# A change to a kernel

A Trainium2 kernel in raw Bass. Each change is traced through the code before it is run; then its result is given, and at the end why.

## The inputs

From the reference program:

~~~python
kernel_name = 'mk_xattn_ffn_d1_seqx_r4_d5b3d6'
~~~

The reference program's inputs, by name, type and shape:

~~~text
x: float32 [4, 512, 256]
ctx_1024: float32 [4, 512, 256]
L0_xattn_wq: float32 [256, 256]
L0_xattn_wk: float32 [256, 256]
L0_xattn_wv: float32 [256, 256]
L0_xattn_wo: float32 [256, 256]
L0_ffn_w1: float32 [4, 256, 1024]
L0_ffn_b1: float32 [4, 1024]
L0_ffn_w2: float32 [4, 1024, 256]
L0_ffn_b2: float32 [4, 256]
L0_ffn_wr: float32 [256, 4]
L0_ffn_br: float32 [4]
~~~

## The kernel

This version passes the check below. Parts that the changes do not touch are left out, as marked.

~~~python
import concourse.bass as bass
from concourse import mybir
from contextlib import ExitStack
F32 = mybir.dt.float32
F32R = mybir.dt.float32r
I32 = mybir.dt.int32
U32 = mybir.dt.uint32
ACT = mybir.ActivationFunctionType
ALU = mybir.AluOpType
X = mybir.AxisListType.X
P = 128
B, L, D = 4, 512, 256
# ... lines 13 to 17 left out
H, E = 1024, 4
HC = H // P
# ... lines 20 to 40 left out
def xattn_ffn_kernel(nc, x, ctx_in, wq, wk, wv, wo, w1, b1, w2, b2, wr, br, consts, out):
    with ExitStack() as stack:
        at = [16512]
        def place(name, shape, dt=F32):
            n = 4
            for s in shape[1:]:
                n *= s
            t = nc.alloc_sbuf_tensor_at(name, shape, dt, offset=at[0])
            at[0] += (n + 31) // 32 * 32
            return t
# ... lines 51 to 59 left out
        w2hi = place("w2hi", [P, E, HC, D], F32R)
        w2lo = place("w2lo", [P, E, HC, D], F32R)
        b1t = place("b1t", [P, E, HC])
# ... lines 63 to 83 left out
        pick = place("pick", [P, 2, NI, E])
        posf = place("positions_f", [P, 2, NI])
        pos = place("positions", [P, B, 2, NI], I32)
        den = place("den", [P, 2, NI])
        gate = place("gate", [P, NI])
        gsplit = place("gate_split", [P, 2, NI, E])
        scr = place("scratch_row", [1, 6, E + 1])
        counts = place("counts", [1, E])
        scri = place("scratch_int", [1, 2, E], I32)
        ge = place("tile_ge", [1, E, NT])
        gd = place("tile_gd", [1, E, NT])
        tbf = place("table_f", [1, 3, NT])
        blank = place("blank_row", [P, 1, ROW])
        b1c = place("b1_tile", [P, 2, HC])
        idt = place("tokens_tile", [P, 2, NS, 1], I32)
        gt = place("gates_tile", [P, 2, NS, 1])
        meta = place("rows_meta", [P, 2, NS, ROW - D])
        phases = at[0]
        wq_s = place("wq_s", [P, DC, D])
        wk_s = place("wk_s", [P, DC, D])
        spec = place("spectra", [P, 2, DC, L])
        ks = place("k_spectrum", [P, 2, 2, D])
        prods = place("products", [P, 2, 4, D])
        fx = place("folded_x", [P, NI, D])
        fc = place("folded_ctx", [P, NI, D])
        xn = place("x_ring", [P, 2, NI, D])
        fct = place("folding_ctx", [P, 2, D])
        cross = place("cross_spectrum", [P, 2, 2, D])
        evens = place("even_part", [P, DC, TS])
        cs = place("ctx_ring", [P, 2, NI, D])
        cwo = place("ctx_wo", [P, DC, 2, D])
        vwo = place("value_wo", [P, DC, 2, D])
        mixt = place("mix_t", [P, DC, P])
        wv_s = place("wv_s", [P, DC, D])
        wo_s = place("wo_s", [P, DC, D])
        b1rows = place("b1rows", [E * HC, P])
        w2stage = place("w2_stage", [P, 2, 2, D])
        stats = place("stats", [P, NI, 6])
        mv = place("mean_var", [P, NI, 2])
        rstd = place("rstd", [P, NI, 1])
        vare = place("var_eps", [P, NI, 1])
        nmr = place("neg_mean_rstd", [P, NI, 1])
        top = place("top_values", [P, DC, 8])
        topi = place("top_lags", [P, DC, 8], U32)
        ntop = place("neg_max", [P, DC, 1])
        lag = place("lag_mod", [P, 2, DC, 8], I32)
        ex6 = place("exp6", [P, DC, 8])
        sum6 = place("sum6", [P, 2, DC, 1])
        hit = place("hits", [P, DC, KTOP, DH])
        mix16 = place("mix16", [P, DC, DH])
        mix = place("mix", [P, DC, P])
        gam = place("gelu_b1", [P, E * HC])
        gamhi = place("gelu_b1_hi", [P, E * HC], F32R)
        gamlo = place("gelu_b1_lo", [P, E * HC], F32R)
        xs = place("residual_ring", [P, 2, NI, D])
        corr = place("corr", [P, DC, L])
        xt2 = nc.alloc_sbuf_tensor_at("xhat_t", [P, DC, L], F32, offset=at[0] - DC * L * 4)
        start_pay = at[0]
        pay = place("rows_ring", [P, 2, NI, ROW])
        end_a = at[0]
        start_xs1 = start_pay - DC * L * 4 - NI * D * 4
        at[0] = phases
        w1hi = place("w1hi", [P, 2, DC, H], F32R)
        w1lo = place("w1lo", [P, 2, DC, H], F32R)
        xhi = place("xhat_hi", [P, 2, DC, TS], F32R)
        xlo = place("xhat_lo", [P, 2, DC, TS], F32R)
        xg = place("rows_in", [P, 2, NS, ROW])
        kb = place("row_shift", [P, E, D])
        hs = place("hidden", [P, HC, TS])
        hhi = place("hidden_hi", [P, 2, HC, TS], F32R)
        end_hhi = at[0]
        hlo = place("hidden_lo", [P, 2, HC, TS], F32R)
        assert at[0] - HC * TS * 4 <= start_xs1 and at[0] <= start_pay
        yk = place("y_shifted", [P, NS, D])
        yg = place("y_gated", [P, 2, NS, D])
        assert at[0] - NS * D * 4 <= start_pay + NI * ROW * 4
        end_b = at[0]
        at[0] = end_hhi - HC * TS * 4
        ck = place("gelu_b1_w2", [P, E, D])
        assert at[0] <= end_hhi
        assert max(end_a, end_b) <= nc.sbuf_usable_end
        ps = stack.enter_context(nc.psum_tensor("banks", [P, 8, L], F32))
        SPEC, KEV, QEV, KOD, INV = 0, 2, 3, 4, 6
        ATT, LOG = 4, 2
        XT, HB, YB = 0, 1, 5
        CB, XH, LOGL = (3, 6), (5, 7), 7
        def log_bank(b):
            return LOGL if b == B - 1 else LOG
        s_cst, s_wqk, s_wvo, s_wr, s_b1, s_b2, s_w1 = [sem(n) for n in
            ("rest_of_constants_in", "wq_wk_in", "wv_wo_in", "wr_br_in", "b1_in", "b2_in", "w1_in")]
# ... lines 174 to 177 left out
        s_cin = [sem(f"ctx_in{i}") for i in range(2)]
        s_dfull, s_dfree = sem("bank01_full"), sem("bank01_free")
        s_b1x, s_b1t = sem("b1_transposed"), sem("b1_copied")
        s_mv, s_rstd, s_xn, s_fx, s_fc = [sem(n) for n in ("x_stats", "x_rstd", "x_normed", "x_folded", "ctx_folded")]
# ... lines 182 to 184 left out
        s_cwo, s_cwoc, s_vwo, s_vwoc, s_mt, s_mtc, s_att, s_x1 = [sem(n) for n in
# ... lines 186 to 189 left out
        s_chosen, s_pre, s_rank, s_route, s_table = [sem(n) for n in
            ("chosen_ready", "prefix_ready", "prefix_read", "route_ready", "table_ready")]
        s_scat = [sem(f"scattered{i}") for i in range(2)]
        s_xtl, s_xtlc, s_cka = sem("last_xhat_transposed"), sem("last_xhat_t_copied"), sem("first_c_read")
# ... lines 194 to 204 left out
        uses = [("front", b, k) for b in range(2) for k in range(4)]
        for b in range(B):
            if b:
                uses += [("xhat", b - 1, k) for k in range(2)]
            if b + 2 < B:
                uses += [("front", b + 2, k) for k in range(4)]
        use_of = {u: n for n, u in enumerate(uses)}
        NUSE = len(uses)
        KF = HC // 2
# ... lines 214 to 223 left out
        def _(sp):
# ... lines 225 to 233 left out
            def load_ctx(b):
                if b >= 2:
                    sp.wait_ge(s_fc, b - 1)
                    sp.wait_ge(s_cwo, 2 * (b - 1))
                sp.dma_start(cs[:, b % 2, :, :], ctx_in[b].rearrange("(i p) d -> p i d", p=P)).then_inc(s_cin[b % 2], 16)
# ... lines 239 to 258 left out
            def x1_out(b):
                sp.wait_ge(s_x1, b + 1)
# ... lines 261 to 277 left out
            sp.wait_ge(s_fc, B)
# ... lines 279 to 297 left out
        def _(pool):
# ... lines 299 to 313 left out
            def fold_ctx(b):
                pool.wait_ge(s_cin[b % 2], 16 * (b // 2 + 1))
                if b:
                    pool.wait_ge(s_dfull, use_of["front", b - 1, 1] + 1)
                c = cs[:, b % 2, :, :]
                step(nc.gpsimd.tensor_tensor(fct[:, :, :], c[:, 0:2, :], c[:, 2:4, :], ALU.add))
                nc.gpsimd.tensor_tensor(fc[:, 2:4, :], c[:, 0:2, :], c[:, 2:4, :], ALU.subtract)
                nc.gpsimd.tensor_tensor(fc[:, 0, :], fct[:, 0, :], fct[:, 1, :], ALU.add)
                step(nc.gpsimd.tensor_tensor(fc[:, 1, :], fct[:, 0, :], fct[:, 1, :], ALU.subtract))
                nc.gpsimd.memset(mhalf[:, :, :], -0.5).then_inc(s_fc, 1)
# ... lines 324 to 338 left out
                r = b % 2
                pool.wait_ge(s_route, b + 1)
                pool.wait_ge(s_xhat, b + 1)
                for k in choices:
                    for i in range(NI):
                        pool.indirect_dma_start(
                            out=rows[:, :], out_offset=bass.IndirectOffsetOnAxis(ap=pos[:, b, k, i:i + 1], axis=0),
                            in_=pay[:, r, i, :], in_offset=None, bounds_check=ROWS - 1,
                            oob_is_err=True).then_inc(s_scat[r], 16)
            def split_w1(t, r, first=False):
                if first and t == 0:
                    pool.wait_ge(s_table, 1)
                e = pool.value_load(table[0:1, 0, bass.ds(t, 1)], min_val=0, max_val=E - 1)
                pool.wait_ge(s_w1hi, 2 * t + 2)
                if not first:
                    pool.wait_ge(s_h, HC * (t - 1))
                for c in range(DC):
                    nc.gpsimd.tensor_tensor(w1lo[:, r, c, :], w1raw[:, bass.ds(e, 1), c, :].rearrange("p a h -> p (a h)"),
                                            w1hi[:, r, c, :].bitcast(F32), ALU.subtract).then_inc(s_w1lo, 1)
            step(nc.gpsimd.memset(mhalf[:, :, :], -0.5))
            step(nc.gpsimd.memset(hold[:, :], 0.0))
            rsqrt(0, mv, vare, rstd, nmr, s_mv, s_rstd, s_xn)
            load_w1(0)
            rsqrt(1, mv, vare, rstd, nmr, s_mv, s_rstd, s_xn)
            fold_ctx(1)
            load_w1(1)
            step(nc.gpsimd.memset(blank[:, :, :], 0.0))
            nc.gpsimd.memset(blank[:, :, D:D + 1].bitcast(I32), NOBODY).then_inc(s_blank, 1)
            nc.gpsimd.memset(sofar[:, 0, :], 0.0).then_inc(s_blank, 1)
            pool.wait_ge(s_cst, 16)
            cross_spectrum(0)
            for b in range(B):
                if b + 1 < B:
# ... lines 372 to 378 stand in the diff
                    scatter(b - 1, (0,))
                rsqrt(b, mv2, vare2, rstd2, nmr2, s_mv2, s_rstd2, s_xhat)
                if 0 < b < B - 1:
                    scatter(b - 1)
            last_token = pool.to_reg(N - 1)
            def add_rows(t, r, first=False):
                pool.wait_ge(s_meta, 2 * t + 2)
                if not first:
                    pool.wait_ge(s_hold, t)
                    pool.wait_ge(s_add, 32 * t)
                for s in range(NS):
                    pool.wait_ge(s_yk, 2 * t + s + 1)
                    nc.gpsimd.tensor_tensor(yg[:, r, s, :], yk[:, s, :], gt[:, r, s, :].broadcast_to((P, D)),
                                            ALU.mult).then_inc(s_yg, 1)
                pool.wait_ge(s_yg, 2 * t + 2)
                nc.gpsimd.tensor_tensor(hold[:, 1:2], hold[:, 0:1], hold[:, 0:1], ALU.add).then_inc(s_hold, 1)
                for s in range(NS):
                    pool.indirect_dma_start(
                        out=out_rows, out_offset=bass.IndirectOffsetOnAxis(ap=idt[:, r, s, :], axis=0),
                        in_=yg[:, r, s, :], in_offset=None, bounds_check=last_token, oob_is_err=False,
                        compute_op=ALU.add).then_inc(s_add, 16)
            def tile(t, r, turn, edge=None):
                if edge != "last":
                    split_w1(t + 1, 1 - r, edge == "first")
                if edge != "first":
                    add_rows(t - 1, 1 - r, edge == "second")
            split_w1(1, 1, True)
            scatter(B - 2, (1,))
            split_w1(2, 0)
            split_w1(3, 1)
            scatter(B - 1)
            pool.wait_ge(s_scat[0], 16 * 2 * NI * (B // 2))
            pool.wait_ge(s_x1out, 16 * B)
# ... lines 412 to 422 left out
        def _(act):
# ... lines 424 to 431 left out
            def from_bank(use, dst):
                act.wait_ge(s_dfull, use + 1)
                nc_act(dst, ps[:, SPEC + use % 2, :], ACT.Copy).then_inc(s_dfree, 1)
            def front(b, src):
                if b:
                    act.wait_ge(s_kq, 4 * b)
                for k in (2 * src, 2 * src + 1):
                    from_bank(use_of["front", b, k], spec[:, k // 2, k % 2, :])
# ... lines 440 to 443 left out
            def split_w2(k):
                if k + 1 < 4 * E:
                    if k:
                        act.wait_ge(s_w2, k)
                    load_w2(k + 1)
                act.wait_ge(s_w2in[k % 2], 16 * (k // 2 + 1))
                e, h = k // 4, 2 * (k % 4)
                nc_act(w2hi[:, e, h:h + 2, :], w2stage[:, k % 2, :, :], ACT.Copy).then_inc(s_w2hi, 1)
# ... lines 452 to 488 left out
            def copy_xhat(b):
# ... lines 490 to 499 left out
                for k in range(2):
                    from_bank(use_of["xhat", b, k], xt2[:, k, :])
# ... lines 502 to 504 left out
            def split_w1(t, r, first=False):
                e = act.value_load(table[0:1, 0, bass.ds(t, 1)], min_val=0, max_val=E - 1)
                if not first:
                    act.wait_ge(s_h, HC * (t - 1))
                    act.wait_ge(s_w1lo, 2 * t - 2)
                    act.wait_ge(s_gelu, HC * (t - 1))
# ... lines 511 to 514 left out
            def split_x(t, r, first=False):
                act.wait_ge(s_tr, t + 1)
                if not first:
                    act.wait_ge(s_h, HC * (t - 1))
                nc_act(xhi[:, r, :, :], ps[:, XT, :], ACT.Copy).then_inc(s_xhi, 1)
            def gelus(t, r, first=False, hs_=range(HC)):
                act.wait_ge(s_b1c, t + 1)
                for h in hs_:
                    act.wait_ge(s_h, HC * t + 2 * (h // 2) + 2)
# ... lines 524 to 526 left out
                           bias=b1c[:, r, h:h + 1]).then_inc(s_gelu, 1)
            def tile(t, r, turn, edge=None):
                if edge != "last":
                    split_x(t + 1, 1 - r)
                    split_w1(t + 1, 1 - r)
                gelus(t, r)
            load_w2(0)
            norm_x(0)
            front(0, 0)
            front(0, 1)
            norm_x(1)
            copy_k(0)
            front(1, 0)
            front(1, 1)
            act.wait_ge(s_b1x, 1)
            nc_act(b1t[:, :, :], ps[:, INV + 1, 0:E * HC], ACT.Copy).then_inc(s_b1t, 1)
            evens_copy(0)
            exp_top(0)
            for b in range(B):
                if b + 1 < B:
                    copy_k(b + 1)
                split_w2(4 * b)
                if b:
                    copy_xhat(b - 1)
                else:
                    act.wait_ge(s_b1t, 1)
                    nc_act(gam[:, :], b1t[:, :, :], ACT.Gelu).then_inc(s_gam, 1)
                    act.wait_ge(s_gam, 1)
                    nc_act(gamhi[:, :], gam[:, :], ACT.Copy).then_inc(s_gamhi, 1)
                copy_ctx_wo(b)
                split_w2(4 * b + 1)
                if b == B - 1:
                    act.wait_ge(s_w1, 16 * E)
                    act.wait_ge(s_table, 1)
# ... lines 561 to 576 stand in the diff
                    evens_copy(b + 1, (0,))
                    front(b + 2, 0)
                    front(b + 2, 1)
                    evens_copy(b + 1, (1,))
                elif b + 1 < B:
                    evens_copy(b + 1)
                if b < B - 1:
                    norm_x1(b)
                    exp_top(b + 1)
# ... lines 586 to 591 stand in the diff
            act.wait_ge(s_w2, 4 * E)
            gelus(0, 0, True, range(0, HC - 2))
            copy_xhat(B - 1)
            gelus(0, 0, True, range(HC - 2, HC))
            split_x(1, 1, True)
            split_w1(2, 0)
            split_x(2, 0)
            gelus(1, 1)
            exp_gap(B - 1)
            split_w1(3, 1)
            split_x(3, 1)
            gelus(2, 0)
            tile(3, 1, 1)
            act.wait_ge(s_table, 2)
            in_pairs(act, tile, 4, NT - 2)
            tile(NT - 1, (NT - 1) % 2, (NT - 1) // 2, "last")
        @block.vector
        def _(dve):
            v = nc.vector
            n = [0]
            def step(ins):
                ins.then_inc(s_dve, 1)
                n[0] += 1
                dve.wait_ge(s_dve, n[0])
            def moments(b, src, st, m, read, done):
                if b:
                    dve.wait_ge(read, b)
                for i in range(NI):
                    last = v.bn_stats(st[:, i, :], src[:, i, :])
                step(last)
# ... lines 622 to 630 stand in the diff
                v.tensor_tensor(fc[:, 1, :], corr[:, 0, 0:D], corr[:, 1, 0:D], ALU.subtract).then_inc(s_fc, 1)
            def stats_x(b):
                dve.wait_ge(s_xin[b % 2], 16 * (b // 2 + 1))
                moments(b, xn[:, b % 2, :, :], stats, mv, s_rstd, s_mv)
            def fold_x(b):
                dve.wait_ge(s_xn, b + 1)
                if b:
                    dve.wait_ge(s_dfull, use_of["front", b - 1, 3] + 1)
                a = xn[:, b % 2, :, :]
                step(v.tensor_tensor(fx[:, 2:4, :], a[:, 0:2, :], a[:, 2:4, :], ALU.subtract))
                step(v.tensor_tensor(a[:, 0:2, :], a[:, 0:2, :], a[:, 2:4, :], ALU.add))
                v.tensor_tensor(fx[:, 0, :], a[:, 0, :], a[:, 1, :], ALU.add)
                v.tensor_tensor(fx[:, 1, :], a[:, 0, :], a[:, 1, :], ALU.subtract).then_inc(s_fx, 1)
            def split_w2(k):
                dve.wait_ge(s_w2hi, k + 1)
                e, h = k // 4, 2 * (k % 4)
                v.tensor_tensor(w2lo[:, e, h:h + 2, :], w2stage[:, k % 2, :, :], w2hi[:, e, h:h + 2, :].bitcast(F32),
                                ALU.subtract).then_inc(s_w2, 1)
            def products(b):
                for eo in range(2):
                    dve.wait_ge(s_kq, 4 * b + 2 * eo + 2)
                    dve.wait_ge(s_kev, 2 * b + eo + 1)
                    if b:
                        dve.wait_ge(s_cross, 2 * b - 1 + eo)
                    q = ps[:, QEV + 2 * eo, :].rearrange("p (r c) -> p r c", r=2)
                    v.tensor_tensor(prods[:, eo, 0:2, :], q, ks[:, eo, :, :], ALU.mult)
                    v.tensor_tensor(prods[:, eo, 2:4, :], q, ks[:, eo, ::-1, :], ALU.mult).then_inc(s_prod, 1)
            def top_lags(b):
                if b >= 2:
                    dve.wait_ge(s_log, b - 1)
                for c in range(DC):
                    dve.wait_ge(s_even, 2 * b + c + 1)
                    odd = ps[:, INV + c, TS:2 * TS]
                    v.tensor_tensor(corr[:, c, 0:TS], evens[:, c, :], odd, ALU.add)
                    v.tensor_tensor(corr[:, c, TS:L], evens[:, c, :], odd, ALU.subtract).then_inc(s_corr, 1)
                for c in range(DC):
                    dve.wait_ge(s_corr, 2 * b + c + 1)
                    last = v.max(top[:, c, :], corr[:, c, :])
                step(last)
                v.tensor_scalar(ntop[:, :, :], top[:, :, 0:1], -1.0, None, ALU.mult).then_inc(s_ntop, 1)
                for c in range(DC):
                    last = v.max_index(topi[:, c, :], top[:, c, :], corr[:, c, :])
                step(last)
                step(v.tensor_scalar(lag[:, 0, :, :], topi[:, :, :], -1.0, const("LAG0"), ALU.mult, ALU.add))
                step(v.tensor_scalar(lag[:, 1, :, :], lag[:, 0, :, :], DH - 1, None, ALU.bitwise_and))
                step(v.tensor_tensor(hit[:, :, :, :], lag[:, 1, :, 0:KTOP].unsqueeze(3).broadcast_to((P, DC, KTOP, DH)),
                                     const("IOTA16").unsqueeze(1).unsqueeze(1).broadcast_to((P, DC, KTOP, DH)),
                                     ALU.is_equal))
                dve.wait_ge(s_exp6, b + 1)
                step(v.reciprocal(sum6[:, 1, :, :], sum6[:, 0, :, :]))
                step(v.tensor_tensor(ex6[:, :, 0:KTOP], ex6[:, :, 0:KTOP],
                                     sum6[:, 1, :, :].broadcast_to((P, DC, KTOP)), ALU.mult))
                step(v.tensor_tensor(hit[:, :, :, :], hit[:, :, :, :],
                                     ex6[:, :, 0:KTOP].unsqueeze(3).broadcast_to((P, DC, KTOP, DH)), ALU.mult))
                step(v.tensor_reduce(mix16[:, :, :], hit[:, :, :, :].rearrange("p c i d -> p c d i"), X, ALU.add))
                if b:
                    dve.wait_ge(s_mt, b)
                for c in range(DC):
                    last = v.tensor_tensor(mix[:, c, :].rearrange("p (d h) -> p d h", d=DH),
                                           mix16[:, c, :].unsqueeze(2).broadcast_to((P, DH, HP)),
                                           const("BLOCK").rearrange("p (d h) -> p d h", d=DH), ALU.mult)
                last.then_inc(s_mix, 1)
            def add_att(b):
                dve.wait_ge(s_att, b + 1)
                dve.wait_ge(s_xres[b % 2], 16 * (b // 2 + 1))
                xb = xs[:, b % 2, :, :].rearrange("p i d -> p (i d)")
                v.tensor_tensor(xb, ps[:, ATT:ATT + 2, :].rearrange("p a n -> p (a n)"), xb, ALU.add).then_inc(s_x1, 1)
                dve.wait_ge(s_x1, b + 1)
                moments(b, xs[:, b % 2, :, :], stats2, mv2, s_rstd2, s_mv2)
            def choose(b):
                dve.wait_ge(s_log, b + 1)
                step(v.tensor_tensor(lg[:, :, 0:E], ps[:, log_bank(b), 0:NI * E].rearrange("p (i e) -> p i e", e=E),
                                     br_s[:, :].unsqueeze(1).broadcast_to((P, NI, E)), ALU.add))
                for i in range(NI):
                    last = v.max(best[:, i, :], lg[:, i, :])
                step(last)
                if b:
                    dve.wait_ge(s_exg, b)
                v.tensor_tensor(gap[:, :], best[:, :, 1], best[:, :, 0], ALU.subtract).then_inc(s_gap, 1)
                for i in range(NI):
                    last = v.max_index(besti[:, i, :], best[:, i, :], lg[:, i, :])
                step(last)
                for k in range(2):
                    last = v.tensor_tensor(onehot[:, k, :, :], besti[:, :, k:k + 1].broadcast_to((P, NI, E)),
                                           const("EXPERT").unsqueeze(1).broadcast_to((P, NI, E)), ALU.is_equal)
                step(last)
                step(v.tensor_tensor(chosen[:, :, :], onehot[:, 0, :, :], onehot[:, 1, :, :], ALU.add))
                for i in range(NI):
                    ins = v.tensor_tensor(sofar[:, NI * b + i + 1, :], sofar[:, NI * b + i, :], chosen[:, i, :], ALU.add)
                    if i < NI - 1:
                        step(ins)
                ins.then_inc(s_chosen, 1)
            def route(b):
                r = b % 2
                dve.wait_ge(s_pre, b + 1)
                if b in (NEB - 1, B - 1):
                    v.tensor_copy(counts[:, :], ps[0:1, log_bank(b), 96:96 + E])
                v.tensor_tensor(rank[:, :, :], ps[:, log_bank(b), 64:64 + NI * E].rearrange("p (i e) -> p i e", e=E),
                                const("REGION").rearrange("p (i e) -> p i e", e=E), ALU.add).then_inc(s_rank, 1)
                dve.wait_ge(s_rank, b + 1)
                for k in range(2):
                    last = v.tensor_tensor(pick[:, k, :, :], onehot[:, k, :, :], rank[:, :, :], ALU.mult)
                step(last)
                step(v.tensor_reduce(posf[:, :, :], pick[:, :, :, :], X, ALU.add))
                v.tensor_copy(pos[:, b, :, :], posf[:, :, :])
                if b >= 2:
                    dve.wait_ge(s_scat[r], 16 * 2 * NI * (b // 2))
                v.tensor_copy(pay[:, r, :, D:D + 1].bitcast(I32), ct[:, COLS["TOKEN"][0] + NI * b:COLS["TOKEN"][0] + NI * (b + 1)].unsqueeze(2))
                dve.wait_ge(s_exg, b + 1)
                step(v.tensor_scalar(den[:, 0, :], exg[:, :], 1.0, None, ALU.add))
                step(v.reciprocal(den[:, 1, :], den[:, 0, :]))
                step(v.tensor_tensor(gate[:, :], exg[:, :], den[:, 1, :], ALU.mult))
                v.tensor_tensor(gsplit[:, 0, :, :], onehot[:, 0, :, :], den[:, 1, :].unsqueeze(2).broadcast_to((P, NI, E)), ALU.mult)
                step(v.tensor_tensor(gsplit[:, 1, :, :], onehot[:, 1, :, :], gate[:, :].unsqueeze(2).broadcast_to((P, NI, E)), ALU.mult))
                v.tensor_tensor(pay[:, r, :, D + 1:ROW], gsplit[:, 0, :, :], gsplit[:, 1, :, :], ALU.add).then_inc(s_route, 1)
# ... lines 746 to 792 left out
            def split_h(t, r, early=False):
                if not early:
                    dve.wait_ge(s_f2, 2 * t - 2)
                for q in range(KF):
                    dve.wait_ge(s_gelu, HC * t + 2 * q + 2)
# ... lines 798 to 809 left out
            def take_in(t, r, turn, first=False):
                dve.wait_ge(s_xg[r], 16 * (turn + 1))
                if not first:
                    dve.wait_ge(s_meta, 2 * t - 2)
                v.tensor_copy(meta[:, r, :, :], xg[:, r, :, D:ROW]).then_inc(s_taken, 1)
            def pass_meta(t, r, first=False):
                e = dve.value_load(table[0:1, 0, bass.ds(t, 1)], min_val=0, max_val=E - 1)
                dve.wait_ge(s_taken, t + 1)
                if not first:
                    dve.wait_ge(s_add, 32 * (t - 1))
                v.tensor_copy(idt[:, r, :, :], meta[:, r, :, 0:1].bitcast(I32)).then_inc(s_meta, 1)
                v.tensor_copy(gt[:, r, :, :], meta[:, r, :, bass.ds(e + 1, 1)]).then_inc(s_meta, 1)
            def tile(t, r, turn, edge=None):
                if edge != "last":
                    take_in(t + 1, 1 - r, turn + r, edge == "first")
                    split_x(t + 1, 1 - r)
                split_h(t, r, edge in ("first", "second"))
                if edge != "first":
                    shift_y(t - 1, edge == "second")
                pass_meta(t, r, edge in ("first", "second"))
            def row_shift(half):
                dve.wait_ge(s_ck, 2 * half + 2)
                if half == 0:
                    dve.wait_ge(s_b2, 16)
                flat = "p e d -> p (e d)"
                es = slice(2 * half, 2 * half + 2)
                v.tensor_tensor(ck[:, es, :].rearrange(flat), ps[:, CB[half], :], kb[:, es, :].rearrange(flat),
                                ALU.add).then_inc(s_cka, 1)
                if half == 0:
                    return
                dve.wait_ge(s_cka, 2)
                v.tensor_tensor(kb[:, :, :], kb[:, :, :], ck[:, :, :], ALU.subtract)
                step(v.tensor_reduce(csum[:, :], ck[:, :, :].rearrange("p e d -> p d e"), X, ALU.add))
# ... lines 843 to 849 stand in the diff
            products(0)
            dve.wait_ge(s_blank, 2)
            dve.wait_ge(s_wr, 32)
            dve.wait_ge(s_cst, 16)
            top_lags(0)
            for b in range(B):
                if b + 1 < B:
                    products(b + 1)
                split_w2(4 * b)
                if b == B - 1:
                    first_table()
                    split_w2(4 * b + 1)
                if b + 2 < B:
# ... lines 863 to 892 stand in the diff
            dve.wait_ge(s_x1out, 16 * B)
            take_in(2, 0, 1)
            split_x(2, 0)
            route(B - 1)
            split_h(1, 1, True)
            for q in range(2):
                dve.wait_ge(s_scat[q], 16 * 2 * NI * (B // 2 - q))
            shift_y(0, True)
            second_table()
            pass_meta(1, 1, True)
            take_in(3, 1, 1)
            split_x(3, 1)
            split_h(2, 0)
            shift_y(1)
            pass_meta(2, 0)
            tile(3, 1, 1)
            dve.wait_ge(s_table, 2)
            in_pairs(dve, tile, 4, NT - 2)
            tile(NT - 1, (NT - 1) % 2, (NT - 1) // 2, "last")
            shift_y(NT - 1)
        @block.tensor
        def _(pe):
            mm = nc.tensor.matmul
            ident = const("IDENT")
            def take_bank(use):
                if use >= 2:
                    pe.wait_ge(s_dfree, use - 1)
                return ps[:, SPEC + use % 2, :]
            def front(b):
                for src, f, ready in ((0, fc, s_fc), (1, fx, s_fx)):
                    pe.wait_ge(ready, b + 1)
                    for c in range(DC):
                        bank = take_bank(use_of["front", b, 2 * src + c])
# ... lines 926 to 932 left out
                        last.then_inc(s_dfull, 1)
            def project(b):
                pe.wait_ge(s_dfree, use_of["front", b, 3] + 1)
                for eo in range(2):
                    for src, w in ((0, wk_s), (1, wq_s)):
                        bk = KEV + 2 * eo + src
                        if b:
# ... lines 940 to 945 left out
                            if b >= 2:
                                if eo == 1:
                                    pe.wait_ge(s_x1, b - 1)
                                elif src == 0:
                                    if b > 2:
                                        pe.wait_ge(s_rank, b - 2)
# ... lines 952 to 968 left out
            def ctx_wo(b):
                pe.wait_ge(s_corr, 2 * b + 2)
                for c in range(DC):
                    for half in range(2):
                        for k in range(2):
                            last = mm(ps[:, INV + c, half * D:(half + 1) * D],
                                      cs[:, b % 2, 2 * half + k, c * P:(c + 1) * P], wo_s[:, k, :],
# ... lines 976 to 998 left out
            def transpose_xhat(b):
                pe.wait_ge(s_xhat, b + 1)
                if b == B - 1:
                    pe.wait_ge(s_x1, B)
                    pe.wait_ge(s_cwoc, 2 * B)
                for c in range(DC):
                    bank = ps[:, XH[c], :] if b == B - 1 else take_bank(use_of["xhat", b, c])
                    for i in range(NI):
                        last = nc.tensor.transpose(bank[:, i * P:(i + 1) * P], pay[:, b % 2, i, c * P:(c + 1) * P], ident)
                    last.then_inc(s_xtl if b == B - 1 else s_dfull, 1)
            def logits(b):
                if b == B - 1:
                    pe.wait_ge(s_xtlc, 2)
                else:
                    pe.wait_ge(s_dfree, use_of["xhat", b, 1] + 1)
# ... lines 1014 to 1028 left out
            def unmoved(e):
                pe.wait_ge(s_w2, 4 * (e + 1))
                pe.wait_ge(s_gamlo, 1)
                if e < 2:
                    pe.wait_ge(s_prod, 2 * B)
                else:
                    pe.wait_ge(s_mtc, B)
                dst = ps[:, CB[e // 2], (e % 2) * D:(e % 2 + 1) * D]
                for h in range(HC):
                    j = e * HC + h
                    for k, (g, w) in enumerate(((gamhi, w2hi), (gamhi, w2lo), (gamlo, w2hi))):
                        last = mm(dst, g[:, j:j + 1].broadcast_to((P, P)), w[:, e, h, :],
                                  start=(h == 0 and k == 0), stop=(h == HC - 1 and k == 2))
                last.then_inc(s_ck, 1)
            pe.wait_ge(s_fwd, 16)
            front(0)
            pe.wait_ge(s_wqk, 32)
            project(0)
            front(1)
            pe.wait_ge(s_cst, 16)
            pe.wait_ge(s_b1, 16)
            nc.tensor.transpose(ps[:, INV + 1, 0:E * HC], b1rows[:, :], const("IDENT", E * HC)[:, 0:E * HC]).then_inc(s_b1x, 1)
            inverse(0, (0,))
            pe.wait_ge(s_b1t, 1)
            inverse(0, (1,))
            pe.wait_ge(s_wvo, 32)
            pe.wait_ge(s_wr, 32)
            for b in range(B):
                if b + 1 < B:
                    project(b + 1)
                else:
                    unmoved(0)
                    unmoved(1)
                if b:
                    transpose_xhat(b - 1)
                ctx_wo(b)
                if b:
                    logits(b - 1)
                value_wo(b)
                if b:
                    prefix(b - 1)
                attend(b)
                if b + 2 < B:
                    inverse(b + 1, (0,))
                    front(b + 2)
                    inverse(b + 1, (1,))
                elif b + 1 < B:
                    inverse(b + 1)
            def transpose_tile(t, r, turn, first=False):
                pe.wait_ge(s_xg[r], 16 * (turn + 1))
                if not first:
                    pe.wait_ge(s_xlo, t)
                for c in range(DC):
                    for s in range(NS):
                        last = nc.tensor.transpose(ps[:, XT, c * TS + s * P:c * TS + (s + 1) * P],
                                                   xg[:, r, s, c * P:(c + 1) * P], ident)
                last.then_inc(s_tr, 1)
            def up(t, r, first=False):
                pe.wait_ge(s_xlo, t + 1)
                pe.wait_ge(s_w1lo, 2 * t + 2)
                for h in range(HC):
                    if not first:
                        pe.wait_ge(s_gelu, HC * (t - 1) + 2 * (h // 2) + 2)
                    dst = ps[:, HB + h // 2, (h % 2) * TS:(h % 2 + 1) * TS]
                    w = slice(h * P, (h + 1) * P)
                    for c in range(DC):
                        mm(dst, w1hi[:, r, c, w], xhi[:, r, c, :], start=(c == 0), stop=False)
                        mm(dst, w1hi[:, r, c, w], xlo[:, r, c, :], start=False, stop=False)
                        last = mm(dst, w1lo[:, r, c, w], xhi[:, r, c, :], start=False, stop=(c == DC - 1))
                    last.then_inc(s_h, 1)
            def down(t, r, first=False):
                e = pe.value_load(table[0:1, 0, bass.ds(t, 1)], min_val=0, max_val=E - 1)
                pe.wait_ge(s_hlo, KF * t + KF)
                for s in range(NS):
                    if not first:
                        pe.wait_ge(s_yk, 2 * t - 1 + s)
                    dst = ps[:, YB + s, 0:D]
                    for h in range(HC):
                        hh, hl = (m[:, r, h, s * P:(s + 1) * P] for m in (hhi, hlo))
                        whi, wlo = (m[:, bass.ds(e, 1), h, :].rearrange("p a d -> p (a d)") for m in (w2hi, w2lo))
                        mm(dst, hh, whi, start=(h == 0), stop=False)
                        mm(dst, hh, wlo, start=False, stop=False)
                        last = mm(dst, hl, whi, start=False, stop=(h == HC - 1))
                    last.then_inc(s_f2, 1)
            def tile(t, r, turn, edge=None):
                if edge != "last":
                    transpose_tile(t + 1, 1 - r, turn + r)
                up(t, r, edge == "first")
                if edge != "first":
                    down(t - 1, 1 - r, edge == "second")
# ... lines 1119 to 1131 stand in the diff
            prefix(B - 1)
            pe.wait_ge(s_cka, 2)
            down(0, 0, True)
            tile(2, 0, 1)
            tile(3, 1, 1)
            pe.wait_ge(s_table, 2)
            in_pairs(pe, tile, 4, NT - 2)
            tile(NT - 1, (NT - 1) % 2, (NT - 1) // 2, "last")
            down(NT - 1, (NT - 1) % 2)
def constant_table(np):
    c = np.zeros((P, NCONST), np.float64)
    def put(name, a):
        lo, hi = COLS[name]
        c[:, lo:hi] = a
    t = np.arange(P)[:, None]
    half = np.arange(P // 2)[None, :]
    def wave(t, k):
        return 2 * np.pi * ((t * k) % L) / L
    im = -np.sin(wave(t, 4 * half))
    im[:, 0] = np.cos(wave(t[:, 0], L // 2))
    put("F_AA", np.concatenate([np.cos(wave(t, 4 * half)), im], 1))
    put("F_AB", np.concatenate([np.cos(wave(t, 4 * half + 2)), -np.sin(wave(t, 4 * half + 2))], 1))
    odd = 2 * np.arange(P)[None, :] + 1
    put("F_B", np.concatenate([f for k in range(2) for f in (np.cos(wave(t + k * P, odd)), -np.sin(wave(t + k * P, odd)))], 1))
    even = np.concatenate([4 * half[0], 4 * half[0] + 2])[:, None]
    tau = np.arange(TS)[None, :]
    re, im = 2 / L * np.cos(wave(tau, even)), -2 / L * np.sin(wave(tau, even))
    re[0], im[0] = 1 / L, np.cos(wave(tau[0], L // 2)) / L
    put("G_RE", re)
    put("G_IE", im)
    put("G_RO", 2 / L * np.cos(wave(tau, odd.T)))
    put("G_IO", -2 / L * np.sin(wave(tau, odd.T)))
    p = np.arange(P)
    put("IDENT", np.eye(P))
# ... lines 1166 to 1195 left out
~~~

## The check

Each version is built for the chip and then run in the instruction-level simulator with its race detector on. The run must end, and the outputs must be finite and agree with the reference within bounds. A version can fail by a data race, a semaphore race, a deadlock, NaN or inf, wrong values, a read of memory that it has not written, or a refusal by the build. The simulator fills memory that was never written with NaN and refuses most reads of bytes that still belong to an earlier tile.

## Change 1, to the kernel above

~~~diff
--- before.py
+++ after.py
@@ -372,7 +372,8 @@
                     cross_spectrum(b + 1)
                 if b + 2 < B:
                     rsqrt(b + 2, mv, vare, rstd, nmr, s_mv, s_rstd, s_xn)
-                    fold_ctx(b + 2)
+                    if b + 2 == 3:
+                        fold_ctx(3)
                     load_w1(b + 2)
                 if b == B - 1:
                     split_w1(0, 0, True)
@@ -561,16 +562,12 @@
                     act.wait_ge(s_kq, 4 * B)
                     act.wait_ge(s_prod, 2 * B)
                     split_w1(0, 0, True)
-                    split_w2(4 * b + 2)
                 copy_value_wo(b, (0,))
                 copy_mix(b)
                 copy_value_wo(b, (1,))
                 if b + 2 < B:
                     norm_x(b + 2)
-                if b < B - 1:
-                    split_w2(4 * b + 2)
-                else:
-                    split_w2(4 * b + 3)
+                split_w2(4 * b + 2)
                 if b:
                     exp_gap(b - 1)
                 if b + 2 < B:
@@ -586,6 +583,7 @@
                     split_w2(4 * b + 3)
             act.wait_ge(s_fx, B)
             split_x(0, 0, True)
+            split_w2(4 * E - 1)
             split_w1(1, 1, True)
             norm_x1(B - 1)
             act.wait_ge(s_x1, B)
@@ -622,9 +620,12 @@
                 for i in range(NI):
                     last = v.bn_aggr(m[:, i, :], st[:, i, :])
                 last.then_inc(done, 1)
-            def fold_first_ctx():
-                dve.wait_ge(s_cin[0], 16)
-                c = cs[:, 0, :, :]
+            def fold_ctx_early(b):
+                dve.wait_ge(s_cin[b % 2], 16 * (b // 2 + 1))
+                if b:
+                    dve.wait_ge(s_fc, b)
+                    dve.wait_ge(s_dfull, use_of["front", b - 1, 1] + 1)
+                c = cs[:, b % 2, :, :]
                 step(v.tensor_tensor(fc[:, 2:4, :], c[:, 0:2, :], c[:, 2:4, :], ALU.subtract))
                 step(v.tensor_tensor(corr[:, :, 0:D], c[:, 0:2, :], c[:, 2:4, :], ALU.add))
                 v.tensor_tensor(fc[:, 0, :], corr[:, 0, 0:D], corr[:, 1, 0:D], ALU.add)
@@ -843,7 +844,7 @@
                 v.tensor_tensor(kb[:, :, :], kb[:, :, :], csum[:, :].unsqueeze(1).broadcast_to((P, E, D)), ALU.add).then_inc(s_kb, 1)
             v.memset(lg[:, :, :], -3.0e38)
             stats_x(0)
-            fold_first_ctx()
+            fold_ctx_early(0)
             fold_x(0)
             stats_x(1)
             fold_x(1)
@@ -863,30 +864,31 @@
                     stats_x(b + 2)
                 if b:
                     choose(b - 1)
-                split_w2(4 * b + (1 if b < B - 1 else 2))
+                if b == 0:
+                    fold_ctx_early(2)
+                if b < B - 1:
+                    split_w2(4 * b + 1)
                 if b + 2 < B:
                     fold_x(b + 2)
                 if b == 0:
                     dve.wait_ge(s_gamhi, 1)
                     v.tensor_tensor(gamlo[:, :], gam[:, :], gamhi[:, :].bitcast(F32), ALU.subtract).then_inc(s_gamlo, 1)
+                if b:
+                    route(b - 1)
+                split_w2(4 * b + 2)
                 if b == B - 1:
-                    split_w2(4 * b + 3)
-                if b:
-                    route(b - 1)
-                if b < B - 1:
-                    split_w2(4 * b + 2)
-                else:
+                    row_shift(0)
                     take_in(0, 0, 0, True)
                     split_x(0, 0)
                 add_att(b)
                 if b < B - 1:
                     top_lags(b + 1)
                     split_w2(4 * b + 3)
-            row_shift(0)
-            row_shift(1)
+            split_w2(4 * E - 1)
             split_h(0, 0, True)
             take_in(1, 1, 0, True)
             split_x(1, 1)
+            row_shift(1)
             choose(B - 1)
             pass_meta(0, 0, True)
             dve.wait_ge(s_kb, 1)
@@ -1119,13 +1121,13 @@
             pe.wait_ge(s_dfree, NUSE)
             transpose_tile(0, 0, 0, True)
             unmoved(2)
-            unmoved(3)
             pe.wait_ge(s_rank, B - 1)
             pe.wait_ge(s_cka, 1)
             pe.wait_ge(s_x1, B)
             up(0, 0, True)
+            transpose_tile(1, 1, 0)
             transpose_xhat(B - 1)
-            transpose_tile(1, 1, 0)
+            unmoved(3)
             logits(B - 1)
             transpose_tile(2, 0, 1)
             up(1, 1)
~~~

### Trace

1. The diff, hunk by hunk.
   - Pool loop: `fold_ctx(b + 2)` now runs only for 3. Touches `fc`, `fct`, `s_fc`, `s_dfull`.
   - ACT loop: `split_w2(14)` moves to after `copy_value_wo(3, (1,))`, and `split_w2(15)` leaves the loop.
   - ACT tail: `split_w2(4 * E - 1)` stands after `split_x(0, 0, True)`. Touches `w2stage`, `w2hi`, `s_w2hi`.
   - DVE: `fold_first_ctx` becomes `fold_ctx_early(b)`, with waits on `s_cin`, `s_fc`, `s_dfull` and scratch in `corr`.
   - DVE prologue: renamed call.
   - DVE loop: `fold_ctx_early(2)` at b = 0; the w2 splits are reordered; `row_shift(0)` moves before `take_in(0, ...)` and `add_att(3)`.
   - DVE tail: `split_w2(15)` precedes `split_h(0, ...)`; `row_shift(1)` moves after `split_x(1, 1)`. Touches `ck`, `kb`, `hlo`, bank 6.
   - PE tail: `unmoved(3)` moves after `up(0)`, `transpose_tile(1)` and `transpose_xhat(3)`.

2. `s_fc` now has alternating producers. Could an increment be confused? Fold 0 on DVE gives 1. Pool fold 1 waits `s_dfull` for ("front", 0, 1), which PE posts after `pe.wait_ge(s_fc, 1)`; it gives 2. DVE fold 2 waits `s_fc` at 2 and gives 3. Pool fold 3 waits for ("front", 2, 1), posted after PE saw `s_fc` at 3. The values come in a forced order, closed by `dve.wait_ge(s_fc, b)` and the `s_dfull` waits.

3. Is `fc` free when DVE writes fold 2? ("front", 1, 1) has use number 5, so the wait is `s_dfull >= 6`. `front` handles `fc` first (src 0, k = 0 and 1), so both fc reads of batch 1 are complete. Closed. The input wait is `s_cin[0] >= 32`, the second load into slot 0.

4. Could that input wait deadlock? `load_ctx(2)` waits `s_fc >= 1` and `s_cwo >= 2`. PE reaches `ctx_wo(0)` after `project(1)`, whose products DVE already waited for, and after `s_corr >= 2` from `top_lags(0)`. None of these lies behind the fold. The order of loads on the SP queue is left out, so this closes only for the printed waits.

5. `corr` as scratch at b = 0: `top_lags(0)` finished its `max_index` reads with `step(last)`, and `top_lags(1)` rewrites `corr` later on DVE. `xt2` shares its bytes, but `copy_xhat(0)` needs the transpose of `pay`, behind `s_xhat` at 1, after `add_att(0)`. Closed.

6. The moved `row_shift(0)` writes `ck[:, 0:2]`, which is overlaid. Offsets are taken from `phases`, with DC = 2, NI = 4, TS = 256, NS = 2 and ROW = 261 as the printed slices imply.
   - Phase A: `wq_s`, `wk_s` to 4096; `spec` 12288; `ks` 16384; `prods` 24576; `fx` 28672; `fc` 32768; `xn` 40960; `fct` 43008; `cross` 47104; `evens` 49152; `cs` 57344; `cwo` 61440; `vwo` 65536; `mixt` 65536 to 66560; `wv_s` to 68608; `wo_s` to 70656.
   - Phase B: `w1hi` 16384; `w1lo` 32768; `xhi` 36864; `xlo` 40960; `xg` 4176 padded to 4192, so 45152; `kb` 49248; `hs` 57440; `hhi` 73824.
   - `ck` starts at 73824 - 8192 = 65632. Its first half covers 65632 to 67680: most of `mixt` and part of `wv_s`.

7. Are the readers of `mixt` and `wv_s` finished at that write? PE's order at b = 3 is `unmoved(0)`, `unmoved(1)`, `transpose_xhat(2)`, `ctx_wo(3)`, `logits(2)`, `value_wo(3)`, `prefix(2)`, `attend(3)`. `row_shift(0)` itself waits only `s_ck >= 2` (after `unmoved(1)`) and `s_b2`. The preceding `route(2)` waits `s_pre >= 3`, after `prefix(2)`; the Trainium skill's TensorE page says matmuls complete in program order, so `value_wo(3)` is done and `wv_s` is safe if that is its reader.

8. `mixt` remains. `split_w2(14)` on DVE waits `s_w2hi >= 15`, posted by ACT after `copy_mix(3)`, so the write of `mixt` is past. The read is not: the attention matmul that consumes the transposed mix comes in `attend(3)`, after `prefix(2)`, and signals `s_att`. Its body is left out, but `mixt` is the copied transpose of `mix`, and the only PE step after `copy_mix` that produces `ATT` is `attend`. The wait `dve.wait_ge(s_att, b + 1)` sits in `add_att(3)`, now after `row_shift(0)`. In the old order it came first. So DVE's write of 65632 to 66560 and PE's read of `mixt` have nothing printed between them.

9. Could some other DVE wait imply `attend(3)`? ACT's `split_w2(14)` waits only `s_w2 >= 14` and `s_w2in`; `s_exg`, `s_pre` and `s_rank` all belong to batch 2. None depends on `s_att` at 4. The suspicion stands as a write against an unordered read.

10. PE tail, banks: `up(0)` writes banks 1 to 4 after `s_cka >= 1`, `transpose_xhat(3)` writes 5 and 7, and `unmoved(2)` and `unmoved(3)` share bank 6 as successive closed groups on disjoint columns. No bank fault here.

11. Are operands of `unmoved(3)` still intact? It reads `gamhi` and `gamlo`. Continuing phase A: `b1rows` 71168; `w2stage` 75264; the small tiles through `sum6` 75872; `hit` 76640 with DH = 16; `mix16` 76768; `mix` 77792; `gam` 77920; `gamhi` 78048; `gamlo` 78176. `hlo` slot 0 spans 73824 to 82016 and holds 1024 bytes per h, so h = 4 begins at 77920, on `gamhi`.

12. What orders `split_h(0)` against that read? Previously `row_shift(1)`, with `s_ck >= 4`, came before it. Now `split_h(0)` waits on `s_gelu`. `gelus(0)` for h = 0 to 5 follows `s_h` and `act.wait_ge(s_w2, 4 * E)`; neither needs `unmoved(3)` to end. PE issues `unmoved(3)` after `up(0)`, so s_h gives no order. The exact store lines of `split_h` are left out, yet hlo slot 0 is what `down(0)` reads behind `s_hlo`. This is a second unordered overwrite.

13. Does the w2 reorder deadlock? ACT posts `s_w2hi` 16 after `split_x(0)`; DVE's `split_w2(15)` waits for it, then posts `s_w2` 16 for both `unmoved(3)` and ACT's gelus. `split_x(0)` on ACT needs `s_tr >= 1` from PE's `transpose_tile(0)`, ahead of any of these. No cycle closes.

14. Forecast: the run should stop on a data race. First is `row_shift(0)` writing `ck` over `mixt` without waiting for `s_att` at 4, unordered on every schedule. Next is `split_h(0)` writing `hlo` over `gamhi` and `gamlo` while `unmoved(3)` may still read them. Wrong values could follow from either, but the race is met first.

Verdict before the run: it fails with a data race (chance of passing: 4 in 100).

### Result

The version failed with a data race.

~~~text
RaceCondition: Single-core race (core 0)
WRITE(gelu_b1_w2_143) without proper synchronization with prior op READ(mix_t_106) which is PE instruction #327, but this WRITE is only synchronized with PE instructions through #326.
Prior Instruction I-3356 :  PE Matmult wait:S[value_wo_copied]>=7 out=[dt.float32@banks_set+2048:[[4096, 128], [1, 512]]] in=[dt.float32@value_wo_105_set:[[1024, 128], [1, 512]], dt.float32@mix_t_106_set:[[256, 128], [1, 128]]] start_tensor_calc=True stop_tensor_calc=True tile_size=(128, 128) tile_position=(0, 0) 
Current Instruction I-2259 : DVE TensorTensor wait:S[b2_in]>=16 out=[dt.float32@gelu_b1_w2_143_set:[[1024, 128], [1, 512]]] in=[dt.float32@banks_set+1536:[[4096, 128], [1, 512]], dt.float32@row_shift_137_set:[[1024, 128], [1, 512]]] op=AluOpType.add  update:S[first_c_read]++1
~~~

## Trying a fix

Step 8 found it: PE #327 is the bank 4 matmul of `attend(3)` reading `mix_t`, and the DVE write of `ck` waits only for `b2_in`. `row_shift(0)` must wait for `s_att` at 4. Step 12's `gamhi`/`gamlo` overwrite likewise needs `s_ck` at 4 before `split_h(0)`.

~~~diff
--- before.py
+++ after.py
@@ -833,4 +833,5 @@
                 if half == 0:
                     dve.wait_ge(s_b2, 16)
+                    dve.wait_ge(s_att, B)
                 flat = "p e d -> p (e d)"
                 es = slice(2 * half, 2 * half + 2)
@@ -886,4 +887,5 @@
                     split_w2(4 * b + 3)
             split_w2(4 * E - 1)
+            dve.wait_ge(s_ck, E)
             split_h(0, 0, True)
             take_in(1, 1, 0, True)
~~~

`add_att(3)` already trusts `s_att` at 4 for the whole attention result, so that count covers the last `mixt` read. `s_ck` at 4 covers `unmoved(3)`; it and the PE steps ahead of it need `split_w2(15)`, `split_x(0)` and `add_att(3)`, all earlier on DVE; no printed cycle closes. The risks are a left-out SP wait ahead of `transpose_tile(1)` that makes a deadlock, or a third overlay race hidden so far, such as `hlo` over batch 2's `xs`. A pass is likelier. Chance of passing: 82 in 100.

The patched version passed the check.

The run confirms that both waits together build and pass with no deadlock; the patched version was not run on a chip. The `s_att` wait cures the reported fault. The `s_ck` wait was not tested alone. It also holds back `hlo` below h = 4 and `take_in(1)`, giving up their overlap with `unmoved(3)`.

"waits only for `b2_in`" is false: `dve.wait_ge(s_ck, 2 * half + 2)` also precedes the write. That `s_att` covers the last `mixt` read rests on the left-out body of `attend`.

## Why change 1 failed

A write to overlaid bytes must be ordered after the last read of those bytes in the buffer beneath, whichever engine makes that read. The rule comes from the message and from the Trainium skill's overview: engines run independently, and unsynchronised access to the same memory is a real hazard. Before the change, `add_att(3)` and `row_shift(1)` stood ahead of the two writes with the waits that covered them. After the change neither wait stood ahead, so a chip could overwrite attention weights that PE is still reading.

The trace in hindsight. Steps 6 to 9 decided it and hold: the byte overlap, then the missing `s_att` wait; the recount gives the same numbers. Step 8 inferred the `mixt` read although the body of `attend` is left out, and the message confirms it.

The second fault, steps 11 and 12, was not run separately and rests on left-out store lines, so it is likely. The patched version guards against it by a wait for `s_ck` at 4 before `split_h(0)`. The passing run keeps the fold and w2 reordering, so no deadlock arose there.

To carry over. When a write to an overlaid buffer, a read of a buffer beneath it, or the wait that orders them is moved, work out the bytes of every older buffer beneath it and check that a wait still ahead of the write covers the last read of the shared bytes of each, not merely their last write.
